# A change to a kernel

A Trainium2 kernel in raw Bass. Each change is traced through the code before it is run; then its result is given, and at the end why.

## The inputs

From the reference program:

~~~python
kernel_name = 'mk_flamingo_gated_d2_seqx_r8_d65f54'
~~~

The reference program's inputs, by name, type and shape:

~~~text
x: float32 [4, 256, 256]
ctx_2048: float32 [4, 256, 256]
pos_BxS2: int32 [4, 256]
itok_BxS_4096_4607: int32 [4, 256]
mask_Bx1xS2_ff0: float32 [4, 1, 256]
g_xattn: float32 [2]
g_ffn: float32 [2]
L0_ffn_norm_w: float32 [256]
L0_ffn_gate_w: float32 [32, 256]
L0_ffn_w13: float32 [32, 256, 256]
L0_ffn_w2: float32 [32, 128, 256]
L0_ffn_shared_gate_w: float32 [256, 128]
L0_ffn_shared_up_w: float32 [256, 128]
L0_ffn_shared_down_w: float32 [128, 256]
L1_xattn_Wq: float32 [2048, 256]
L1_xattn_Wk: float32 [512, 256]
L1_xattn_Wv: float32 [512, 256]
L1_xattn_Wo: float32 [256, 2048]
L1_xattn_q_norm_w: float32 [128]
L1_xattn_k_norm_w: float32 [128]
L1_ffn_gate_w: float32 [8, 256]
L1_ffn_expert_fc1: float32 [8, 176, 256]
L1_ffn_expert_fc2: float32 [8, 176, 256]
L1_ffn_expert_proj: float32 [8, 256, 176]
L1_ffn_shared_fc1: float32 [704, 256]
L1_ffn_shared_fc2: float32 [704, 256]
L1_ffn_shared_proj: float32 [256, 704]
L1_ffn_shared_gate_w: float32 [1, 256]
~~~

## The kernel

This version passes the check below. Parts that the changes do not touch are left out, as marked.

~~~python
from contextlib import ExitStack
import concourse.bass as bass
from concourse import mybir
ALU = mybir.AluOpType
ACT = mybir.ActivationFunctionType
F32 = mybir.dt.float32
F32R = mybir.dt.float32r
BF16 = mybir.dt.bfloat16
I32 = mybir.dt.int32
U32 = mybir.dt.uint32
AX = mybir.AxisListType.X
P = 128
B, S, D = 4, 256, 256
TOK = B * S
NT = TOK // P
TPB = S // P
DK = D // P
# ... lines 18 to 21 left out
HEADS, KVH, HD = 16, 4, 128
REP = HEADS // KVH
SCALE = float(1.0 / (HD ** 0.5))
ROT = HD // 2
# ... lines 26 to 30 left out
MAGIC = 12582912.0
# ... lines 32 to 40 left out
def newton_rsqrt(dve, link, y, v, t):
    newton_seed(dve, link, y, v)
    for _ in range(3):
        newton_iteration(dve, link, y, v, t)
def layer_norm_stats(dve, link, x, st):
    for i in range(NT):
        ins = dve.bn_stats(st.six[:, i, :], x[:, i, :])
    link(ins)
    for i in range(NT):
        ins = dve.bn_aggr(st.mv[:, i, :], st.six[:, i, :])
    link(ins)
    link(dve.tensor_scalar(st.var[:, :], st.mv[:, :, 1], 1e-5, None, ALU.add))
    newton_rsqrt(dve, link, st.rstd[:, :], st.var[:, :], st.tmp[:, :])
def chain(engine, sem):
    n = [0]
    def link(ins):
        n[0] += 1
        ins.then_inc(sem, 1)
        engine.wait_ge(sem, n[0])
    return link
class Stats:
    def __init__(self, sb, tag):
        self.six = sb(tag + "_six", [P, NT, 6], F32)
        self.mv = sb(tag + "_mv", [P, NT, 2], F32)
        self.var = sb(tag + "_var", [P, NT], F32)
        self.tmp = sb(tag + "_tmp", [P, NT], F32)
        self.rstd = sb(tag + "_rstd", [P, NT], F32)
def tiled(dram):
    return dram.rearrange("(i p) d -> p i d", p=P)
def fp8_round(dve, link, q, y, c, scale):
    link(dve.tensor_scalar(y, y, scale, FP8_MAX, ALU.mult, ALU.min))
    link(dve.tensor_scalar(y, y, -FP8_MAX, None, ALU.max))
    link(dve.tensor_scalar(c.bitcast(U32), y.bitcast(U32), 0x7F800000, None, ALU.bitwise_and))
    link(dve.tensor_scalar(c, c, 2.0 ** -6, 1.5 * 2.0 ** 20, ALU.max, ALU.mult))
    link(dve.tensor_tensor(y, y, c, ALU.add))
    link(dve.tensor_tensor(q, y, c, ALU.subtract))
def stage_a(nc, k, a):
    with ExitStack() as scope:
        sb = lambda n, s, d: scope.enter_context(nc.sbuf_tensor(n, s, d))
        sem = lambda n: scope.enter_context(nc.semaphore(n))
        st = Stats(sb, "a")
# ... lines 82 to 86 left out
        zq = sb("a_zq", [P, NT, D], BF16)
        cq = sb("a_cq", [P, NT, D], BF16)
# ... lines 89 to 120 stand in the diff
            sp.dma_start(k.X[:, :, :], tiled(a["x"])).then_inc(x_in, 16)
            sp.dma_start(ctx[:, :, :], tiled(a["ctx"])).then_inc(ctx_in, 16)
            sp.wait_ge(zero_ready, 1)
            rows = k.xbuf.rearrange("(n p r) d -> n p (r d)", p=P, r=8)
            for n in range(SLOTS // (8 * P)):
                sp.dma_start(rows[n], k.zeros[:, :]).then_inc(filled, 16)
# ... lines 127 to 147 stand in the diff
        @block.gpsimd
        def _(pool):
            link = chain(pool, pool_step)
            pool.memset(k.zeros[:, :], 0.0).then_inc(zero_ready, 1)
            pool.memset(k.ident[:, :], 0.0)
            pool.memset(k.identb[:, :], 0.0)
            pool.memset(k.tril[:, :], 1.0)
            pool.memset(k.half_pi[:, :], float(3.141592653589793 / 2))
            link(pool.memset(k.onesb[:, :], 1.0))
            for m in (k.ident, k.identb):
# ... lines 158 to 160 left out
                               base=0, pattern=[[1, P]], channel_multiplier=-1)
            pool.iota(k.expert_id[:, :], pattern=[[1, E0]], base=0, channel_multiplier=0,
# ... lines 163 to 179 stand in the diff
            pe.wait_ge(ctx_in, 16)
            for n in range(4):
                for t in range(4):
# ... lines 183 to 190 stand in the diff
                    ins = pe.transpose(turned[c][:, i * P:(i + 1) * P], zq[:, i, c * P:(c + 1) * P], k.identb[:, :])
                ins.then_inc(zq_turned, 1)
            pe.wait_ge(zqT_ready, 2)
            pe.wait_ge(zq_ready, 2)
            for i in range(NT):
                if i == 0:
                    pe.wait_ge(ctxT_ready, 4)
                out = banks[i // 2][:, (i % 2) * D:(i % 2) * D + D]
                for c in range(DK):
                    ins = pe.matmul(out, zqT[:, c, i * P:(i + 1) * P], cq[:, TPB * (i // TPB) + c, :], start=(c == 0), stop=(c == DK - 1))
                ins.then_inc(product, 1)
        @block.vector
        def _(dve):
            link = chain(dve, dve_step)
            dve.wait_ge(x_in, 16)
            layer_norm_stats(dve, link, k.X, st)
            for i in range(NT):
                ins = dve.tensor_scalar(z[:, i, :], k.X[:, i, :], st.mv[:, i, 0:1], st.rstd[:, i:i + 1], ALU.subtract, ALU.mult)
            link(ins)
# ... lines 210 to 227 stand in the diff
            link(dve.tensor_scalar(qscale[:, :], qscale[:, :], FP8_MAX, None, ALU.mult))
            fp8_round(dve, link, zq[:, :, :], z[:, :, :], grid[:, :, :], qscale[:, 0:1])
# ... lines 230 to 235 left out
            dve.wait_ge(mask_in, 16)
            link(dve.scalar_tensor_tensor(undo[:, 0:1], undo[:, 0:1], undo[:, 1:2], k.tg[:, 0:1], ALU.mult, ALU.mult))
            for i in range(NT):
                ins = dve.scalar_tensor_tensor(k.X[:, i, :], mask[:, i // TPB, :], k.tg[:, 0:1], k.X[:, i, :], ALU.mult, ALU.add)
            link(ins)
            for i in range(NT):
                dve.wait_ge(product, 2 * (i // 2) + 2)
                ins = dve.scalar_tensor_tensor(k.X[:, i, :], banks[i // 2][:, (i % 2) * D:(i % 2) * D + D], undo[:, 0:1], k.X[:, i, :], ALU.mult, ALU.add)
            ins.then_inc(x1_ready, 1)
# ... lines 245 to 247 left out
def stage_b_route(nc, k, a):
    with ExitStack() as scope:
        sb = lambda n, s, d: scope.enter_context(nc.sbuf_tensor(n, s, d))
        sem = lambda n: scope.enter_context(nc.semaphore(n))
        st = Stats(sb, "b")
        rms = sb("b_rms", [P, NT], F32)
        h = sb("b_h", [P, NT, D], F32)
        hT = sb("b_hT", [P, DK, TOK], F32)
# ... lines 256 to 262 left out
        top_id = sb("b_top_id", [P, NT, 8], U32)
# ... lines 264 to 269 left out
        send = sb("b_send", [P, NT * TOP0], U32)
        rel = sb("b_rel", [P, NT, TOP0], F32)
# ... lines 272 to 283 stand in the diff
        shared_up, gate_ready, hidden_ready, shared_out, logits_ready = (
            sem("b_" + n) for n in ("shared_up", "gate_ready", "hidden_ready", "shared_out", "logits_ready"))
        added, attention_in, wkv_in = sem("b_added"), sem("attention_in"), sem("b_wkv_in")
        block = scope.enter_context(nc.Block())
        @block.sync
        def _(sp):
            sp.dma_start(normw[:, :], a["norm_w"].partition_broadcast(P)).then_inc(loaded, 16)
            sp.dma_start(gateT[:, :, :], a["gateT"].rearrange("(c p) e -> p c e", p=P)).then_inc(loaded, 16)
# ... lines 292 to 297 stand in the diff
            for j in range(NB):
                load_expert(sp, k, a, j, j)
            sp.wait_ge(attention_in, 32)
        @block.gpsimd
        def _(pool):
            pool.wait_ge(send_ready, 1)
            for i in range(NT):
                for j in range(TOP0):
                    n = i * TOP0 + j
                    pool.indirect_dma_start(k.xbuf, bass.IndirectOffsetOnAxis(ap=send[:, n:n + 1], axis=0), h[:, i, :], None,
                                            bounds_check=SLOTS - 1, oob_is_err=False).then_inc(sent, 16)
            pool.wait_ge(sent, 16 * NT * TOP0)
        @block.scalar
        def _(act):
# ... lines 312 to 321 stand in the diff
                act.wait_ge(shared_up, half + 1)
                act.activation(sgate[:, half * 512:half * 512 + 512], banks[2 * half][:, :], ACT.Silu).then_inc(gate_ready, 1)
            for n in range(2 * NT):
                act.wait_ge(ctx_done, n + 1)
                act.activation(k.ctx_kv[:, n // 2, 2 * (n % 2):2 * (n % 2) + 2, :].rearrange("p g d -> p (g d)"), banks[4 + n % 2][:, :], ACT.Copy).then_inc(ctx_copied, 1)
# ... lines 327 to 329 left out
            square(NT * KVH - 2)
            square(NT * KVH - 1)
        @block.tensor
        def _(pe):
            pe.wait_ge(h_ready, 1)
            for n in range(4):
                for t in range(4):
# ... lines 337 to 342 stand in the diff
                for c in range(DK):
                    ins = pe.matmul(banks[6][:, i * E0:(i + 1) * E0], hT[:, c, i * P:(i + 1) * P], gateT[:, c, :], start=(c == 0), stop=(c == DK - 1))
            ins.then_inc(logits_done, 1)
            for half in range(2):
                for bank, w in ((banks[2 * half], sgw), (banks[2 * half + 1], suw)):
                    for c in range(DK):
                        ins = pe.matmul(bank[:, :], w[:, c, :], hT[:, c, half * 512:half * 512 + 512], start=(c == 0), stop=(c == DK - 1))
                ins.then_inc(shared_up, 1)
            pe.wait_ge(chosen_ready, 1)
            for j in range(NT - 1):
                pe.matmul(banks[7][:, (j + 1) * E0:NT * E0], k.onesb[:, :],
                          chosen[:, j, :].unsqueeze(1).to_broadcast([P, NT - 1 - j, E0]), start=(j == 0), stop=False, skip_group_check=True)
            pe.matmul(banks[7][:, 0:NT * E0], k.tril[:, :], chosen[:, :, :].rearrange("p i e -> p (i e)"),
                      start=False, stop=True, skip_group_check=True).then_inc(pos_done, 1)
            pe.wait_ge(hidden_ready, 2)
            for i in range(NT):
                ins = pe.matmul(banks[i // 2][:, (i % 2) * D:(i % 2) * D + D], hidden[:, i * P:(i + 1) * P], sdw[:, :], start=True, stop=True)
# ... lines 360 to 365 stand in the diff
                for c in range(DK):
                    ins = pe.matmul(banks[4 + n % 2][:, :], k.ctxT[:, c, (n // 2) * P:(n // 2 + 1) * P],
# ... lines 368 to 370 left out
        def _(dve):
            link = chain(dve, dve_step)
            layer_norm_stats(dve, link, k.X, st)
            for i in range(NT):
                ins = dve.tensor_scalar(k.Z[:, i, :], k.X[:, i, :], st.mv[:, i, 0:1], st.rstd[:, i:i + 1], ALU.subtract, ALU.mult)
            link(ins)
            link(dve.tensor_tensor(rms[:, :], st.rstd[:, :], st.rstd[:, :], ALU.mult))
            link(dve.tensor_tensor(st.var[:, :], rms[:, :], st.mv[:, :, 1], ALU.mult))
            link(dve.tensor_scalar(st.var[:, :], st.var[:, :], 1e-6, None, ALU.add))
            newton_rsqrt(dve, link, rms[:, :], st.var[:, :], st.tmp[:, :])
            dve.wait_ge(loaded, 5 * 16)
# ... lines 382 to 387 stand in the diff
                ins = dve.max(top[:, i, :], logits[:, i, :])
# ... lines 389 to 394 left out
            for i in range(NT):
                ins = dve.tensor_tensor(onehot[:, i], k.expert_id[:, :].unsqueeze(1).to_broadcast([P, TOP0, E0]),
                                        idf[:, i, :].unsqueeze(2).to_broadcast([P, TOP0, E0]), ALU.is_equal)
            link(ins)
            with nc.allow_low_precision("a sum of at most one 1 is exact"):
                dve.tensor_reduce(chosen[:, :, :], onehot[:, :, :, :].rearrange("p i k e -> p i e k"), AX, ALU.add).then_inc(chosen_ready, 1)
            dve.tensor_tensor(rel[:, :, :], top[:, :, 0:TOP0], top[:, :, 0:1].to_broadcast([P, NT, TOP0]), ALU.subtract).then_inc(rel_ready, 1)
            dve.wait_ge(pos_done, 1)
            dve.wait_ge(chosen_ready, 1)
            for i in range(NT):
                ins = dve.tensor_tensor(onehot[:, i], onehot[:, i],
                                        banks[7][:, i * E0:(i + 1) * E0].unsqueeze(1).to_broadcast([P, TOP0, E0]), ALU.mult)
            link(ins)
            link(dve.tensor_reduce(place[:, :, :], onehot[:, :, :, :], AX, ALU.add))
            link(dve.tensor_scalar(over[:, :, :], place[:, :, :], CAP - 0.5, float(SKIP), ALU.is_ge, ALU.mult))
            link(dve.tensor_scalar(slotf[:, :, :], place[:, :, :], CAP - 1.0, None, ALU.min))
            link(dve.scalar_tensor_tensor(slotf[:, :, :], idf[:, :, :], float(CAP), slotf[:, :, :], ALU.mult, ALU.add))
            dve.tensor_copy(k.fetch[:, :].rearrange("p (i k) -> p i k", k=TOP0), slotf[:, :, :])
            dve.tensor_tensor(send[:, :].rearrange("p (i k) -> p i k", k=TOP0), slotf[:, :, :], over[:, :, :], ALU.add).then_inc(send_ready, 1)
            dve.wait_ge(exp_ready, 1)
            link(dve.tensor_reduce(rel_sum[:, :], rel[:, :, :], AX, ALU.add))
            link(dve.reciprocal(rel_sum[:, :], rel_sum[:, :]))
            link(dve.tensor_tensor(k.share[:, :, :], rel[:, :, :], rel_sum[:, :].unsqueeze(2).to_broadcast([P, NT, TOP0]), ALU.mult))
            for half in range(2):
                dve.wait_ge(gate_ready, half + 1)
                dve.tensor_tensor(hidden[:, half * 512:half * 512 + 512], banks[2 * half + 1][:, :], sgate[:, half * 512:half * 512 + 512], ALU.mult).then_inc(hidden_ready, 1)
            for n in range(NT // 2):
# ... lines 422 to 430 stand in the diff
def stage_b_experts(nc, k, a):
    with ExitStack() as scope:
        sb = lambda n, s, d: scope.enter_context(nc.sbuf_tensor(n, s, d))
        sem = lambda n: scope.enter_context(nc.semaphore(n))
# ... lines 435 to 437 left out
        gate = [sb(f"egate_{j}", [P, CAP], F32) for j in range(2)]
# ... lines 439 to 445 stand in the diff
        x_landed = [sem(f"e_x_landed{j}") for j in range(NB)]
# ... lines 447 to 449 left out
        block = scope.enter_context(nc.Block())
# ... lines 451 to 463 left out
        def _(sp):
            def step(e, j, r):
                at_least(sp, x_turned, e - NB + 1)
                sp.dma_start(x[j][:, :, :], xrows[e]).then_inc(x_landed[j], 16)
                if not isinstance(r, int) or r > 0:
                    sp.wait_ge(up_done, e - NB + 1)
                    sp.wait_ge(down_done, e - NB + 1)
                    load_expert(sp, k, a, e, j)
                    store(e - NB, j)
            def store(e, j):
                sp.wait_ge(y_ready, e + 1)
                sp.dma_start(yrows[e], y[j][:, :, :]).then_inc(stored[j], 16)
            rounds(sp, step)
            for j in range(NB):
                store(E0 - NB + j, j)
            for j in range(NB):
# ... lines 480 to 485 stand in the diff
                if j == 0:
                    at_least(pool, ctx_step, i * 4)
                    pool.tensor_tensor(ctx_c[:, :, :], x, table(k.cos_c, 0, HD), ALU.mult).then_inc(ctx_step, 1)
                elif j == 1:
                    pool.tensor_tensor(ctx_s[:, :, 0:ROT], x[:, :, ROT:HD], table(k.sin_c, 0, ROT), ALU.mult)
                    pool.tensor_tensor(ctx_s[:, :, ROT:HD], x[:, :, 0:ROT], table(k.sin_c, ROT, HD), ALU.mult).then_inc(ctx_step, 1)
                elif j == 2:
                    pool.wait_ge(ctx_step, i * 4 + 2)
                    pool.tensor_tensor(ctx_c[:, :, :], ctx_c[:, :, :], ctx_s[:, :, :], ALU.add).then_inc(ctx_step, 1)
                else:
                    pool.wait_ge(ctx_step, i * 4 + 3)
                    pool.tensor_tensor(x, ctx_c[:, :, :], k.ctx_rstd[:, bass.ds(i * KVH, KVH)].unsqueeze(2).to_broadcast([P, KVH, HD]), ALU.mult)\
                        .then_inc(ctx_step, 1)
# ... lines 499 to 504 left out
        def _(pe):
            def turn(e, j, r):
# ... lines 507 to 525 left out
            def step(e, j, r):
                if j < NB - 1:
                    turn(e + 1, j + 1, r)
                elif not isinstance(r, int) or r < ROUNDS - 1:
                    turn(e + 1, 0, r + 1)
# ... lines 531 to 533 left out
            turn(0, 0, 0)
# ... lines 535 to 537 left out
        def _(act):
            def step(e, j, r):
                act.wait_ge(x_turned, e + 1)
                at_least(act, up_done, e - 1)
                act.activation(xT[j % 2][:, :, :].rearrange("p c s -> p (c s)"), turned[j % 2][:, :], ACT.Copy).then_inc(xT_ready, 1)
                act.wait_ge(up_done, e + 1)
                at_least(act, hid_ready, e - 1)
                act.activation(gate[j % 2][:, :], up[j % 2][:, 0:CAP], ACT.Silu).then_inc(gate_ready, 1)
# ... lines 546 to 551 stand in the diff
                    dve.wait_ge(stored[j], 16 * r)
                dve.tensor_copy(y[j][:, :, :].rearrange("p n d -> p (n d)"), down[j % 2][:, :]).then_inc(y_ready, 1)
            def step(e, j, r):
                dve.wait_ge(gate_ready, e + 1)
                at_least(dve, down_done, e - 1)
                dve.tensor_tensor(hid[j % 2][:, :], up[j % 2][:, CAP:2 * CAP], gate[j % 2][:, :], ALU.mult).then_inc(hid_ready, 1)
                if j > 0:
                    out_copy(e - 1, j - 1, r)
                elif not isinstance(r, int) or r > 0:
                    out_copy(e - 1, NB - 1, r - 1)
            rounds(dve, step)
            out_copy(E0 - 1, NB - 1, ROUNDS - 1)
def stage_b_combine(nc, k):
# ... lines 565 to 574 stand in the diff
                pool.indirect_dma_start(got[:, n, :], None, k.ybuf, bass.IndirectOffsetOnAxis(ap=k.fetch[:, n:n + 1], axis=0),
                                        bounds_check=SLOTS - 1, oob_is_err=False).then_inc(fetched[n // TOP0], 16)
        @block.vector
        def _(dve):
            link = chain(dve, dve_step)
            for i in range(NT):
                dve.wait_ge(fetched[i], 16 * TOP0)
# ... lines 582 to 609 stand in the diff
            for half in range(2):
                for c in range(DK):
                    act.wait_ge(z_turned, 2 * half + c + 1)
                    act.activation(k.zT[:, c, half * 512:half * 512 + 512], banks[2 * half + c][:, :], ACT.Copy)
UNITS = B * KVH
# ... lines 615 to 626 left out
def stage_c(nc, k):
    with ExitStack() as scope:
        sb = lambda n, s, d: scope.enter_context(nc.sbuf_tensor(n, s, d))
        sem = lambda n: scope.enter_context(nc.semaphore(n))
# ... lines 631 to 653 left out
        m.v_lo, m.sq_done, m.newton_step, m.rstd_ready = sem("t_v_lo"), sem("t_sq_done"), sem("t_newton_step"), sem("t_rstd_ready")
# ... lines 655 to 663 left out
        block = scope.enter_context(nc.Block())
        @block.sync
        def _(sp):
            def stage(n):
                at_least(sp, m.proj_done, 3 * n)
                b = n // KVH
                sp.dma_start(zs[:, :, :], k.zT[:, :, bass.ds(b * S, S)]).then_inc(m.staged, 16)
# ... lines 671 to 684 left out
        def _(pe):
# ... lines 686 to 699 left out
            def turn(n, j):
# ... lines 701 to 782 left out
        def _(act):
# ... lines 784 to 814 left out
            def exp(n, t):
# ... lines 816 to 819 left out
                act.activation(prob[t % 4][:, :], score_bank[t % 2][:, :], ACT.Exp, bias=neg_max[:, t % 4:t % 4 + 1], accum_out=total[:, t % 4:t % 4 + 1]).then_inc(m.exp_done, 1)
# ... lines 821 to 868 left out
        def _(dve):
            def newton(n, part):
                count = [NEWTON * n + (0, 6, 9)[part]]
                def link(ins):
                    count[0] += 1
                    ins.then_inc(m.newton_step, 1)
                    dve.wait_ge(m.newton_step, count[0])
# ... lines 876 to 881 left out
                if part == 2:
                    dve.tensor_scalar(nw_y[:, TPB:ROWS], nw_y[:, TPB:ROWS], SCALE, None, ALU.mult).then_inc(m.rstd_ready, 1)
            def turned_lo(n, par, j):
                dve.wait_ge(m.t_hi, 3 * n + j + 1)
                hi, lo = (kT[par][0][:, :], kT[par][1][:, :]) if j == 0 else (qT[par][0][:, j - 1, :], qT[par][1][:, j - 1, :])
                dve.tensor_tensor(lo, turn_bank[:, :], hi.bitcast(F32), ALU.subtract).then_inc(m.t_lo, 1)
# ... lines 888 to 906 left out
            def accumulate(n, r):
# ... lines 908 to 911 left out
                dve.scalar_tensor_tensor(x, out_bank[:, 0:D], k.tg[:, 2:3], x, ALU.mult, ALU.add).then_inc(m.acc_done, 1)
# ... lines 913 to 946 left out
        def _(pool):
            def rope(n, j):
# ... lines 949 to 965 left out
                pool.tensor_tensor(rope_s[:, 0:w, ROT:HD], x[:, :, 0:ROT], s1, ALU.mult).then_inc(m.rope_step, 1)
                pool.wait_ge(m.rope_step, R + 1)
                pool.tensor_tensor(roped_x[j][:, :, :], rope_c[:, 0:w, :], rope_s[:, 0:w, :], ALU.add).then_inc(m.roped, 1)
            def values_lo(n, par):
                pool.wait_ge(m.v_hi, n + 1)
                pool.tensor_tensor(V[par][1][:, 0:TPB, :], ctx_values(n), V[par][0][:, 0:TPB, :].bitcast(F32), ALU.subtract)
                pool.tensor_tensor(V[par][1][:, TPB:4, :], raw_kv[:, :, HD:2 * HD], V[par][0][:, TPB:4, :].bitcast(F32), ALU.subtract).then_inc(m.v_lo, 1)
            def scale(n, j):
                R = 3 * n + j
                pool.wait_ge(m.rstd_ready, n + 1)
# ... lines 976 to 999 left out
def stage_d_route(nc, k, a):
    with ExitStack() as scope:
        sb = lambda n, s, d: scope.enter_context(nc.sbuf_tensor(n, s, d))
        sem = lambda n: scope.enter_context(nc.semaphore(n))
        st = Stats(sb, "r")
        z = sb("r_z", [P, NT, D], F32)
        zT = sb("r_zT", [P, DK, TOK], F32)
# ... lines 1007 to 1016 left out
        banks = [scope.enter_context(nc.psum_tensor(f"r_ps{i}", [P, 512], F32)) for i in range(4)]
        logit_bank = scope.enter_context(nc.psum_tensor("r_psl", [P, 512], F32))
        share_bank = scope.enter_context(nc.psum_tensor("r_pss", [P, 1024], BF16))
        loaded, dve_step, z_ready, z_turned, zT_ready, logits_done, rel_ready, exp_ready, share_ready, share_turned = (
            sem("r_" + n) for n in ("loaded", "dve_step", "z_ready", "z_turned", "zT_ready", "logits_done", "rel_ready", "exp_ready", "share_ready", "share_turned"))
        block = scope.enter_context(nc.Block())
        @block.sync
        def _(sp):
            sp.dma_start(router[:, :, :], a["router"].rearrange("(c p) e -> p c e", p=P)).then_inc(loaded, 16)
            sp.dma_start(k.sel[:, :], a["sel"]).then_inc(loaded, 16)
        @block.tensor
        def _(pe):
            for half in range(2):
                pe.wait_ge(z_ready, 4 * half + 4)
                for c in range(DK):
                    for t in range(4):
                        ins = pe.transpose(banks[2 * half + c][:, t * P:(t + 1) * P], z[:, 4 * half + t, c * P:(c + 1) * P], k.ident[:, :])
                    ins.then_inc(z_turned, 1)
            pe.wait_ge(zT_ready, 4)
            pe.wait_ge(loaded, 32)
            for i in range(NT):
                for c in range(DK):
                    ins = pe.matmul(logit_bank[:, i * RT:(i + 1) * RT], zT[:, c, i * P:(i + 1) * P], router[:, c, :], start=(c == 0), stop=(c == DK - 1))
            ins.then_inc(logits_done, 1)
            pe.wait_ge(share_ready, 1)
            for i in range(NT):
                ins = pe.transpose(share_bank[0:PARTS * RT, i * P:(i + 1) * P], share[:, i].rearrange("p n e -> p (n e)"), k.identb[:, :])
            ins.then_inc(share_turned, 1)
        @block.scalar
        def _(act):
            for half in range(2):
                for c in range(DK):
                    act.wait_ge(z_turned, 2 * half + c + 1)
                    act.activation(zT[:, c, half * 512:half * 512 + 512], banks[2 * half + c][:, :], ACT.Copy).then_inc(zT_ready, 1)
            act.wait_ge(zT_ready, 4)
            act.activation(k.zh[:, :, :], zT[:, :, :], ACT.Copy).then_inc(zT_ready, 1)
            act.wait_ge(rel_ready, 1)
            act.activation(prob[:, :, :], prob[:, :, :], ACT.Exp).then_inc(exp_ready, 1)
            act.wait_ge(share_turned, 1)
            act.activation(k.shareT[:, :], share_bank[0:PARTS * RT, :], ACT.Copy)
        @block.vector
        def _(dve):
            link = chain(dve, dve_step)
            layer_norm_stats(dve, link, k.X, st)
            for i in range(NT):
                dve.tensor_scalar(z[:, i, :], k.X[:, i, :], st.mv[:, i, 0:1], st.rstd[:, i:i + 1], ALU.subtract, ALU.mult).then_inc(z_ready, 1)
# ... lines 1063 to 1092 left out
def stage_d(nc, k, a):
    with ExitStack() as scope:
        sb = lambda n, s, d: scope.enter_context(nc.sbuf_tensor(n, s, d))
        sem = lambda n: scope.enter_context(nc.semaphore(n))
# ... lines 1097 to 1111 left out
        block = scope.enter_context(nc.Block())
# ... lines 1113 to 1120 left out
        def _(sp):
            def load(f, p):
                at_least(sp, m.w_lo, f - 1)
                sp.dma_start(fc[p][:, :], a["fc"][f]).then_inc(landed[p], 16)
                sp.dma_start(pr[p][:, :], a["projT"][f]).then_inc(landed[p], 16)
            over_tiles(sp, load)
        @block.tensor
        def _(pe):
# ... lines 1129 to 1162 left out
        def _(act):
# ... lines 1164 to 1168 left out
            def half_step(f, half):
# ... lines 1170 to 1172 left out
                act.activation(act_x[half][:, :], h1[half][:, :], ACT.Silu).then_inc(m.silu_done, 1)
                act.wait_ge(m.weighted, H + 1)
                at_least(act, m.proj_done, H - 1)
                act.activation(hid[half][0][:, :], act_x[half][:, :], ACT.Copy).then_inc(m.hid_hi, 1)
# ... lines 1177 to 1184 left out
        def _(pool):
            def step(f, p):
                pool.wait_ge(m.w_hi, f + 1)
                pool.tensor_tensor(fcs[p][1][:, :], fc[p][:, :], fcs[p][0][:, :].bitcast(F32), ALU.subtract)
                pool.tensor_tensor(prs[p][1][:, :], pr[p][:, :], prs[p][0][:, :].bitcast(F32), ALU.subtract).then_inc(m.w_lo, 1)
            over_tiles(pool, step)
        @block.vector
        def _(dve):
            def step(f, p):
                for half in range(2):
                    H = 2 * f + half
                    x = act_x[half][:, :]
                    dve.wait_ge(m.silu_done, H + 1)
                    dve.wait_ge(m.h2_done, H + 1)
                    dve.tensor_tensor(x, h2[:, :], x, ALU.mult).then_inc(m.gated, 1)
                    dve.wait_ge(m.gated, H + 1)
                    dve.tensor_tensor(x, spread[:, :], x, ALU.mult).then_inc(m.weighted, 1)
                    dve.wait_ge(m.hid_hi, H + 1)
                    dve.tensor_tensor(hid[half][1][:, :], x, hid[half][0][:, :].bitcast(F32), ALU.subtract).then_inc(m.hid_lo, 1)
            over_tiles(dve, step)
            dve.wait_ge(m.proj_done, 2 * FTILES)
            for j in range(4):
                pair = k.X[:, 2 * j:2 * j + 2, :].rearrange("p i d -> p (i d)")
                dve.scalar_tensor_tensor(pair, y[j][:, :], k.tg[:, 3:4], pair, ALU.mult, ALU.add).then_inc(m.x_done, 1)
def build(nc, a, out):
    with ExitStack() as scope:
        sb = lambda n, s, d: scope.enter_context(nc.sbuf_tensor(n, s, d))
        k = Ctx()
        k.X = sb("X", [P, NT, D], F32)
        k.ident = sb("ident", [P, P], F32)
# ... lines 1215 to 1217 left out
        k.half_pi = sb("half_pi", [P, 1], F32)
        k.expert_id = sb("expert_id", [P, E0], F32)
        k.tg = sb("tg", [P, 4], F32)
        k.cos_q, k.sin_q = sb("cos_q", [P, NT, HD], F32), sb("sin_q", [P, NT, HD], F32)
        k.cos_k, k.sin_k = sb("cos_k", [P, NT, HD], F32), sb("sin_k", [P, NT, HD], F32)
        k.wq = sb("wq", [P, DK, HEADS * HD], F32)
# ... lines 1224 to 1239 stand in the diff
            k.share = moe.enter_context(nc.sbuf_tensor("share", [P, NT, TOP0], F32))
# ... lines 1241 to 1250 stand in the diff
            k.sel = sb("sel", [PARTS * RT, FTILES * P], BF16)
            k.shareT = sb("shareT", [PARTS * RT, TOK], BF16)
# ... lines 1253 to 1255 left out
def stage_out(nc, k, out):
    with ExitStack() as scope:
        stored = scope.enter_context(nc.semaphore("stored"))
        block = scope.enter_context(nc.Block())
        @block.sync
        def _(sp):
            sp.dma_start(tiled(out), k.X[:, :, :]).then_inc(stored, 16)
            sp.wait_ge(stored, 16)
# ... lines 1264 to 1305 left out
~~~

## The check

Each version is built for the chip and then run in the instruction-level simulator with its race detector on. The run must end, and the outputs must be finite and agree with the reference within bounds. A version can fail by a data race, a semaphore race, a deadlock, NaN or inf, wrong values, a read of memory that it has not written, or a refusal by the build. The simulator fills memory that was never written with NaN and refuses most reads of bytes that still belong to an earlier tile.

## Change 1, to the kernel above

~~~diff
--- before.py
+++ after.py
@@ -89,32 +89,18 @@
         zqT = sb("a_zqT", [P, DK, TOK], BF16)
         mask = sb("a_mask", [P, B, D], F32)
         gates = sb("a_gates", [P, 4], F32)
-        posi = sb("a_posi", [2 * NT, P], I32)
-        posf = sb("a_posf", [2 * NT, P], F32)
-        post = sb("a_post", [P, 2 * NT], F32)
-        invf = sb("a_invf", [P, ROT], F32)
-        ang = sb("a_ang", [P, 2 * NT, ROT], F32)
-        turn = sb("a_turn", [P, 2 * NT, ROT], F32)
-        sin = sb("a_sin", [P, 2 * NT, ROT], F32)
-        cos = sb("a_cos", [P, 2 * NT, ROT], F32)
-        qw = sb("a_qw", [P, HD], F32)
-        kw = sb("a_kw", [P, HD], F32)
-        nqw = sb("a_nqw", [P, ROT], F32)
-        nkw = sb("a_nkw", [P, ROT], F32)
         amax = sb("a_amax", [P, 2], F32)
         gmax = sb("a_gmax", [P, 2], F32)
         qscale = sb("a_qscale", [P, 2], F32)
         undo = sb("a_undo", [P, 2], F32)
         banks = [scope.enter_context(nc.psum_tensor(f"a_ps{i}", [P, 512], F32)) for i in range(4)]
         turned = [scope.enter_context(nc.psum_tensor(f"a_pt{i}", [P, TOK], BF16)) for i in range(2)]
-        pospsum = scope.enter_context(nc.psum_tensor("a_pp", [P, 512], F32))
-        x_in, ctx_in, small_in, gates_in, norm_in, mask_in = (sem(n) for n in ("x_in", "ctx_in", "small_in", "gates_in", "norm_in", "mask_in"))
+        x_in, ctx_in, gates_in, mask_in = (sem(n) for n in ("x_in", "ctx_in", "gates_in", "mask_in"))
         filled = sem("a_filled")
         dve_step, pool_step = sem("a_dve_step"), sem("a_pool_step")
         ident_ready, zero_ready, max_local, max_global = (sem(n) for n in ("ident_ready", "zero_ready", "max_local", "max_global"))
         gates_ready, zq_ready, zq_turned, zqT_ready = (sem(n) for n in ("gates_ready", "zq_ready", "zq_turned", "zqT_ready"))
-        ctx_turned, ctxT_ready, product, pos_ready, pos_turned = (sem(n) for n in ("ctx_turned", "ctxT_ready", "product", "pos_ready", "pos_turned"))
-        angle_ready, trig_ready, x1_ready, weights_ready = (sem(n) for n in ("angle_ready", "trig_ready", "x1_ready", "a_weights_ready"))
+        ctx_turned, ctxT_ready, product, x1_ready = (sem(n) for n in ("ctx_turned", "ctxT_ready", "product", "x1_ready"))
         block = scope.enter_context(nc.Block())
         @block.sync
         def _(sp):
@@ -127,21 +113,13 @@
             sp.wait_ge(filled, 16 * (SLOTS // (8 * P)))
         @block.scalar
         def _(act):
-            act.dma_start(posi[0:NT, :], a["pos_ctx"].rearrange("(j p) -> j p", p=P)).then_inc(small_in, 16)
-            act.dma_start(posi[NT:2 * NT, :], a["pos_draft"].rearrange("(j p) -> j p", p=P)).then_inc(small_in, 16)
-            act.dma_start(invf[:, :], a["inv_freq"].partition_broadcast(P)).then_inc(small_in, 16)
             act.dma_start(gates[:, 0:4], a["gates"].partition_broadcast(P)).then_inc(gates_in, 16)
-            act.dma_start(qw[:, :], a["q_norm_w"].partition_broadcast(P)).then_inc(norm_in, 16)
-            act.dma_start(kw[:, :], a["k_norm_w"].partition_broadcast(P)).then_inc(norm_in, 16)
             act.dma_start(mask[:, :, :], a["mask"].partition_broadcast(P)).then_inc(mask_in, 16)
             act.wait_ge(gates_in, 16)
             act.activation(k.tg[:, :], gates[:, :], ACT.Tanh).then_inc(gates_ready, 1)
             for n in range(4):
                 act.wait_ge(ctx_turned, n + 1)
                 act.activation(k.ctxT[:, n // 2, (n % 2) * 512:(n % 2) * 512 + 512], banks[n][:, :], ACT.Copy).then_inc(ctxT_ready, 1)
-            act.wait_ge(angle_ready, 1)
-            act.activation(sin[:, :, :], ang[:, :, :], ACT.Sin).then_inc(trig_ready, 1)
-            act.activation(cos[:, :, :], turn[:, :, :], ACT.Sin, bias=k.half_pi[:, 0:1], scale=-1.0).then_inc(trig_ready, 1)
             for c in range(DK):
                 act.wait_ge(zq_turned, c + 1)
                 act.activation(zqT[:, c, :], turned[c][:, :], ACT.Copy).then_inc(zqT_ready, 1)
@@ -163,17 +141,6 @@
                       allow_small_or_imprecise_dtypes=True).then_inc(ident_ready, 1)
             pool.wait_ge(max_local, 1)
             pool.partition_all_reduce(gmax[:, :], amax[:, :], P, bass.bass_isa.ReduceOp.max).then_inc(max_global, 1)
-            pool.wait_ge(norm_in, 32)
-            link(pool.tensor_scalar(nqw[:, :], qw[:, ROT:HD], -1.0, None, ALU.mult))
-            link(pool.tensor_scalar(nkw[:, :], kw[:, ROT:HD], -1.0, None, ALU.mult))
-            pool.wait_ge(trig_ready, 2)
-            for table_c, table_s, w, nw, j in ((k.cos_c, k.sin_c, kw, nkw, 0), (k.cos_k, k.sin_k, kw, nkw, NT), (k.cos_q, k.sin_q, qw, nqw, NT)):
-                c, s = cos[:, j:j + NT, :], sin[:, j:j + NT, :]
-                bc = lambda v: v.unsqueeze(1).to_broadcast([P, NT, ROT])
-                pool.tensor_tensor(table_c[:, :, 0:ROT], c, bc(w[:, 0:ROT]), ALU.mult)
-                pool.tensor_tensor(table_c[:, :, ROT:HD], c, bc(w[:, ROT:HD]), ALU.mult)
-                pool.tensor_tensor(table_s[:, :, 0:ROT], s, bc(nw[:, :]), ALU.mult)
-                pool.tensor_tensor(table_s[:, :, ROT:HD], s, bc(w[:, 0:ROT]), ALU.mult)
         @block.tensor
         def _(pe):
             pe.wait_ge(ident_ready, 1)
@@ -183,8 +150,6 @@
                     i = 4 * (n % 2) + t
                     ins = pe.transpose(banks[n][:, t * P:(t + 1) * P], ctx[:, i, (n // 2) * P:(n // 2) * P + P], k.ident[:, :])
                 ins.then_inc(ctx_turned, 1)
-            pe.wait_ge(pos_ready, 1)
-            pe.transpose(pospsum[:, 0:2 * NT], posf[:, :], k.ident[0:2 * NT, 0:2 * NT]).then_inc(pos_turned, 1)
             pe.wait_ge(zq_ready, 1)
             for c in range(DK):
                 for i in range(NT):
@@ -210,18 +175,6 @@
             dve.tensor_reduce(amax[:, 0:1], z[:, :, :], mybir.AxisListType.XY, ALU.max, apply_absolute_value=True)
             dve.wait_ge(ctx_in, 16)
             dve.tensor_reduce(amax[:, 1:2], ctx[:, :, :], mybir.AxisListType.XY, ALU.max, apply_absolute_value=True).then_inc(max_local, 1)
-            dve.wait_ge(small_in, 3 * 16)
-            dve.tensor_copy(posf[:, :], posi[:, :]).then_inc(pos_ready, 1)
-            dve.wait_ge(pos_turned, 1)
-            link(dve.tensor_copy(post[:, :], pospsum[:, 0:2 * NT]))
-            link(dve.tensor_tensor(ang[:, :, :], post[:, :].unsqueeze(2).to_broadcast([P, 2 * NT, ROT]),
-                                   invf[:, :].unsqueeze(1).to_broadcast([P, 2 * NT, ROT]), ALU.mult))
-            link(dve.tensor_scalar(turn[:, :, :], ang[:, :, :], 0.15915494309189535, MAGIC, ALU.mult, ALU.add))
-            link(dve.tensor_scalar(turn[:, :, :], turn[:, :, :], MAGIC, None, ALU.subtract))
-            for part in (6.28125, 0.0019340515136718750, 1.2556659146389280e-06):
-                link(dve.scalar_tensor_tensor(ang[:, :, :], turn[:, :, :], -part, ang[:, :, :], ALU.mult, ALU.add))
-            link(dve.tensor_scalar(ang[:, :, :], ang[:, :, :], 3.1415925, -3.1415925, ALU.min, ALU.max))
-            dve.tensor_scalar(turn[:, :, :].bitcast(U32), ang[:, :, :].bitcast(U32), 0x7FFFFFFF, None, ALU.bitwise_and).then_inc(angle_ready, 1)
             dve.wait_ge(max_global, 1)
             link(dve.tensor_scalar(gmax[:, :], gmax[:, :], 1e-12, None, ALU.max))
             link(dve.reciprocal(qscale[:, :], gmax[:, :]))
@@ -272,12 +225,20 @@
         rel_sum = sb("b_rel_sum", [P, NT], F32)
         sgate = sb("b_sgate", [P, TOK], F32)
         hidden = sb("b_hidden", [P, TOK], F32)
-        ctx_sq = sb("b_ctx_sq", [P, NT * KVH, HD], F32)
-        ctx_ssq = sb("b_ctx_ssq", [P, NT * KVH], F32)
-        ctx_tmp = sb("b_ctx_tmp", [P, NT * KVH], F32)
+        ctx_sq = sb("b_ctx_sq", [P, NT * KVH, HD], BF16)
+        posi = sb("b_posi", [2 * NT, P], I32)
+        posf = sb("b_posf", [2 * NT, P], F32)
+        post = sb("b_post", [P, 2 * NT], F32)
+        invf = sb("b_invf", [P, ROT], F32)
+        ang = sb("b_ang", [P, 2 * NT, ROT], F32)
+        turn = sb("b_turn", [P, 2 * NT, ROT], F32)
+        qw, kw = sb("b_qw", [P, HD], F32), sb("b_kw", [P, HD], F32)
+        nqw, nkw = sb("b_nqw", [P, ROT], F32), sb("b_nkw", [P, ROT], F32)
         banks = [scope.enter_context(nc.psum_tensor(f"b_ps{i}", [P, 512], F32)) for i in range(8)]
         ctx_done, ctx_copied, ctx_sq_done = sem("b_ctx_done"), sem("b_ctx_copied"), sem("b_ctx_sq_done")
         loaded, dve_step = sem("b_loaded"), sem("b_dve_step")
+        small_in, pos_ready, pos_turned, pos_read, angle_ready, trig_ready = (
+            sem("b_" + n) for n in ("small_in", "pos_ready", "pos_turned", "pos_read", "angle_ready", "trig_ready"))
         h_ready, h_turned, hT_ready, logits_done, chosen_ready, pos_done = (
             sem("b_" + n) for n in ("h_ready", "h_turned", "hT_ready", "logits_done", "chosen_ready", "pos_done"))
         rel_ready, exp_ready, send_ready, sent = (sem("b_" + n) for n in ("rel_ready", "exp_ready", "send_ready", "sent"))
@@ -292,6 +253,11 @@
             for w, n in ((sgw, "shared_gate"), (suw, "shared_up")):
                 sp.dma_start(w[:, :, :], a[n].rearrange("(c p) f -> p c f", p=P)).then_inc(loaded, 16)
             sp.dma_start(sdw[:, :], a["shared_down"]).then_inc(loaded, 16)
+            sp.dma_start(posi[0:NT, :], a["pos_ctx"].rearrange("(j p) -> j p", p=P)).then_inc(small_in, 16)
+            sp.dma_start(posi[NT:2 * NT, :], a["pos_draft"].rearrange("(j p) -> j p", p=P)).then_inc(small_in, 16)
+            sp.dma_start(invf[:, :], a["inv_freq"].partition_broadcast(P)).then_inc(small_in, 16)
+            sp.dma_start(qw[:, :], a["q_norm_w"].partition_broadcast(P)).then_inc(small_in, 16)
+            sp.dma_start(kw[:, :], a["k_norm_w"].partition_broadcast(P)).then_inc(small_in, 16)
             sp.dma_start(k.wkv[:, :, :], a["wkvT"].rearrange("(c p) n -> p c n", p=P)).then_inc(wkv_in, 16)
             sp.dma_start(k.wq[:, :, :], a["wqT"].rearrange("(c p) n -> p c n", p=P)).then_inc(attention_in, 16)
             sp.dma_start(k.wo[:, :].rearrange("p (h n) -> p h n", n=D), a["woT"].rearrange("(h p) n -> p h n", p=P)).then_inc(attention_in, 16)
@@ -312,10 +278,13 @@
             def square(g):
                 if g % 2 == 0:
                     act.wait_ge(ctx_copied, g // 2 + 1)
-                act.activation(ctx_sq[:, g, :], k.ctx_kv[:, g // KVH, g % KVH, 0:HD], ACT.Square, accum_out=ctx_ssq[:, g:g + 1]).then_inc(ctx_sq_done, 1)
+                act.activation(ctx_sq[:, g, :], k.ctx_kv[:, g // KVH, g % KVH, 0:HD], ACT.Square, accum_out=k.ctx_ssq[:, g:g + 1]).then_inc(ctx_sq_done, 1)
             for n in range(4):
                 act.wait_ge(h_turned, n + 1)
                 act.activation(hT[:, n // 2, (n % 2) * 512:(n % 2) * 512 + 512], banks[n][:, :], ACT.Copy).then_inc(hT_ready, 1)
+            act.wait_ge(angle_ready, 1)
+            act.activation(ang[:, :, :], ang[:, :, :], ACT.Sin).then_inc(trig_ready, 1)
+            act.activation(turn[:, :, :], turn[:, :, :], ACT.Sin, bias=k.half_pi[:, 0:1], scale=-1.0).then_inc(trig_ready, 1)
             act.wait_ge(rel_ready, 1)
             act.activation(rel[:, :, :], rel[:, :, :], ACT.Exp).then_inc(exp_ready, 1)
             for half in range(2):
@@ -337,6 +306,8 @@
                     i = 4 * (n % 2) + t
                     ins = pe.transpose(banks[n][:, t * P:(t + 1) * P], h[:, i, (n // 2) * P:(n // 2) * P + P], k.ident[:, :])
                 ins.then_inc(h_turned, 1)
+            pe.wait_ge(pos_ready, 1)
+            pe.transpose(banks[5][:, 0:2 * NT], posf[:, :], k.ident[0:2 * NT, 0:2 * NT]).then_inc(pos_turned, 1)
             pe.wait_ge(hT_ready, 4)
             pe.wait_ge(loaded, 5 * 16)
             for i in range(NT):
@@ -360,6 +331,7 @@
                 if i % 2 == 1:
                     ins.then_inc(shared_out, 1)
             pe.wait_ge(wkv_in, 16)
+            pe.wait_ge(pos_read, 1)
             for n in range(2 * NT):
                 if n >= 2:
                     pe.wait_ge(ctx_copied, n - 1)
@@ -382,6 +354,19 @@
             for i in range(NT):
                 ins = dve.scalar_tensor_tensor(h[:, i, :], k.Z[:, i, :], rms[:, i:i + 1], normw[:, :], ALU.mult, ALU.mult)
             ins.then_inc(h_ready, 1)
+            dve.wait_ge(small_in, 5 * 16)
+            dve.tensor_copy(posf[:, :], posi[:, :]).then_inc(pos_ready, 1)
+            dve.wait_ge(pos_turned, 1)
+            dve.tensor_copy(post[:, :], banks[5][:, 0:2 * NT]).then_inc(pos_read, 1)
+            dve.wait_ge(pos_read, 1)
+            link(dve.tensor_tensor(ang[:, :, :], post[:, :].unsqueeze(2).to_broadcast([P, 2 * NT, ROT]),
+                                   invf[:, :].unsqueeze(1).to_broadcast([P, 2 * NT, ROT]), ALU.mult))
+            link(dve.tensor_scalar(turn[:, :, :], ang[:, :, :], 0.15915494309189535, MAGIC, ALU.mult, ALU.add))
+            link(dve.tensor_scalar(turn[:, :, :], turn[:, :, :], MAGIC, None, ALU.subtract))
+            for part in (6.28125, 0.0019340515136718750, 1.2556659146389280e-06):
+                link(dve.scalar_tensor_tensor(ang[:, :, :], turn[:, :, :], -part, ang[:, :, :], ALU.mult, ALU.add))
+            link(dve.tensor_scalar(ang[:, :, :], ang[:, :, :], 3.1415925, -3.1415925, ALU.min, ALU.max))
+            dve.tensor_scalar(turn[:, :, :].bitcast(U32), ang[:, :, :].bitcast(U32), 0x7FFFFFFF, None, ALU.bitwise_and).then_inc(angle_ready, 1)
             dve.wait_ge(logits_done, 1)
             link(dve.tensor_copy(logits[:, :, :].rearrange("p i e -> p (i e)"), banks[6][:, 0:NT * E0]))
             for i in range(NT):
@@ -422,9 +407,16 @@
                 dve.wait_ge(shared_out, n + 1)
                 pair = k.Z[:, 2 * n:2 * n + 2, :].rearrange("p i d -> p (i d)")
                 dve.tensor_tensor(pair, pair, banks[n][:, :], ALU.add).then_inc(added, 1)
-            dve.wait_ge(ctx_sq_done, NT * KVH)
-            link(dve.tensor_scalar(ctx_ssq[:, :], ctx_ssq[:, :], 1.0 / HD, 1e-6, ALU.mult, ALU.add))
-            newton_rsqrt(dve, link, k.ctx_rstd[:, :], ctx_ssq[:, :], ctx_tmp[:, :])
+            link(dve.tensor_scalar(nqw[:, :], qw[:, ROT:HD], -1.0, None, ALU.mult))
+            link(dve.tensor_scalar(nkw[:, :], kw[:, ROT:HD], -1.0, None, ALU.mult))
+            dve.wait_ge(trig_ready, 2)
+            for table_c, table_s, w, nw, j in ((k.cos_c, k.sin_c, kw, nkw, 0), (k.cos_k, k.sin_k, kw, nkw, NT), (k.cos_q, k.sin_q, qw, nqw, NT)):
+                c, s = turn[:, j:j + NT, :], ang[:, j:j + NT, :]
+                bc = lambda v: v.unsqueeze(1).to_broadcast([P, NT, ROT])
+                dve.tensor_tensor(table_c[:, :, 0:ROT], c, bc(w[:, 0:ROT]), ALU.mult)
+                dve.tensor_tensor(table_c[:, :, ROT:HD], c, bc(w[:, ROT:HD]), ALU.mult)
+                dve.tensor_tensor(table_s[:, :, 0:ROT], s, bc(nw[:, :]), ALU.mult)
+                dve.tensor_tensor(table_s[:, :, ROT:HD], s, bc(w[:, 0:ROT]), ALU.mult)
 def load_expert(sp, k, a, e, j):
     sp.dma_start(k.w13[j][:, :, :], a["w13"].rearrange("e (c p) f -> e p c f", p=P)[e]).then_inc(k.w_landed[j], 16)
     sp.dma_start(k.w2[j][:, :], a["w2"][e]).then_inc(k.w_landed[j], 16)
@@ -439,7 +431,7 @@
         hid = [sb(f"ehid_{j}", [P, CAP], F32) for j in range(2)]
         y = [sb(f"ey_{j}", [P, 2, D], F32) for j in range(NB)]
         ctx_c, ctx_s = sb("ctx_c", [P, KVH, HD], F32), sb("ctx_s", [P, KVH, HD], F32)
-        ctx_step = sem("e_ctx_step")
+        ctx_step, dve_step, rstd_ready = sem("e_ctx_step"), sem("e_dve_step"), sem("e_rstd_ready")
         turned = [scope.enter_context(nc.psum_tensor(f"eturn{i}", [P, 512], F32)) for i in range(2)]
         up = [scope.enter_context(nc.psum_tensor(f"eup{i}", [P, 512], F32)) for i in range(2)]
         down = [scope.enter_context(nc.psum_tensor(f"edown{i}", [P, 512], F32)) for i in range(2)]
@@ -480,6 +472,7 @@
                 sp.wait_ge(stored[j], 16 * ROUNDS)
         @block.gpsimd
         def _(pool):
+            pool.wait_ge(rstd_ready, 1)
             def ctx_keys(j, i):
                 x = k.ctx_kv[:, bass.ds(i, 1), :, 0:HD].rearrange("p o g d -> p (o g) d")
                 table = lambda t, lo, hi: t[:, bass.ds(i, 1), lo:hi].to_broadcast([P, KVH, hi - lo])
@@ -546,6 +539,10 @@
             rounds(act, step)
         @block.vector
         def _(dve):
+            link = chain(dve, dve_step)
+            link(dve.tensor_scalar(k.ctx_ssq[:, :], k.ctx_ssq[:, :], 1.0 / HD, 1e-6, ALU.mult, ALU.add))
+            newton_rsqrt(dve, link, k.ctx_rstd[:, :], k.ctx_ssq[:, :], k.ctx_tmp[:, :])
+            dve.tensor_copy(k.ctx_tmp[:, 0:1], k.ctx_rstd[:, 0:1]).then_inc(rstd_ready, 1)
             def out_copy(e, j, r):
                 dve.wait_ge(down_done, e + 1)
                 if not isinstance(r, int) or r > 0:
@@ -565,10 +562,14 @@
     with ExitStack() as scope:
         sb = lambda n, s, d: scope.enter_context(nc.sbuf_tensor(n, s, d))
         sem = lambda n: scope.enter_context(nc.semaphore(n))
+        st = Stats(sb, "c")
         got = sb("c_got", [P, NT * TOP0, D], F32)
+        z = sb("c_z", [P, NT, D], F32)
+        banks = [scope.enter_context(nc.psum_tensor(f"c_ps{i}", [P, 512], F32)) for i in range(4)]
         fetched = [sem(f"c_fetched{i}") for i in range(NT)]
-        dve_step = sem("c_dve_step")
+        dve_step, z_ready, z_turned = sem("c_dve_step"), sem("c_z_ready"), sem("c_z_turned")
         block = scope.enter_context(nc.Block())
+        HALF = NT // 2
         @block.gpsimd
         def _(pool):
             for n in range(NT * TOP0):
@@ -582,28 +583,21 @@
                 for j in range(TOP0):
                     link(dve.scalar_tensor_tensor(k.Z[:, i, :], got[:, i * TOP0 + j, :], k.share[:, i, j:j + 1], k.Z[:, i, :], ALU.mult, ALU.add))
                 link(dve.scalar_tensor_tensor(k.X[:, i, :], k.Z[:, i, :], k.tg[:, 1:2], k.X[:, i, :], ALU.mult, ALU.add))
-def stage_c_norm(nc, k):
-    with ExitStack() as scope:
-        sb = lambda n, s, d: scope.enter_context(nc.sbuf_tensor(n, s, d))
-        sem = lambda n: scope.enter_context(nc.semaphore(n))
-        st = Stats(sb, "n")
-        z = sb("n_z", [P, NT, D], F32)
-        banks = [scope.enter_context(nc.psum_tensor(f"n_ps{i}", [P, 512], F32)) for i in range(4)]
-        dve_step, z_ready, z_turned = sem("n_dve_step"), sem("n_z_ready"), sem("n_z_turned")
-        block = scope.enter_context(nc.Block())
-        @block.vector
-        def _(dve):
-            link = chain(dve, dve_step)
-            layer_norm_stats(dve, link, k.X, st)
-            for i in range(NT):
-                dve.tensor_scalar(z[:, i, :], k.X[:, i, :], st.mv[:, i, 0:1], st.rstd[:, i:i + 1], ALU.subtract, ALU.mult).then_inc(z_ready, 1)
+                link(dve.bn_stats(st.six[:, i, :], k.X[:, i, :]))
+                link(dve.bn_aggr(st.mv[:, i, :], st.six[:, i, :]))
+                if i % HALF == HALF - 1:
+                    tiles = slice(i + 1 - HALF, i + 1)
+                    link(dve.tensor_scalar(st.var[:, tiles], st.mv[:, tiles, 1], 1e-5, None, ALU.add))
+                    newton_rsqrt(dve, link, st.rstd[:, tiles], st.var[:, tiles], st.tmp[:, tiles])
+                    for t in range(i + 1 - HALF, i + 1):
+                        dve.tensor_scalar(z[:, t, :], k.X[:, t, :], st.mv[:, t, 0:1], st.rstd[:, t:t + 1], ALU.subtract, ALU.mult).then_inc(z_ready, 1)
         @block.tensor
         def _(pe):
             for half in range(2):
-                pe.wait_ge(z_ready, 4 * half + 4)
+                pe.wait_ge(z_ready, HALF * (half + 1))
                 for c in range(DK):
-                    for t in range(4):
-                        ins = pe.transpose(banks[2 * half + c][:, t * P:(t + 1) * P], z[:, 4 * half + t, c * P:(c + 1) * P], k.ident[:, :])
+                    for t in range(HALF):
+                        ins = pe.transpose(banks[2 * half + c][:, t * P:(t + 1) * P], z[:, HALF * half + t, c * P:(c + 1) * P], k.ident[:, :])
                     ins.then_inc(z_turned, 1)
         @block.scalar
         def _(act):
@@ -1224,16 +1218,19 @@
         k.wkv = sb("wkv", [P, DK, KVH * 2 * HD], F32)
         k.wo = sb("wo", [P, HEADS * D], F32)
         k.ctx_kv = sb("ctx_kv", [P, NT, KVH, 2 * HD], F32)
+        k.zT = sb("zT", [P, DK, TOK], F32)
         k.xbuf = nc.dram_tensor("xbuf", (SLOTS, D), F32, kind="Internal").ap()
         k.ybuf = nc.dram_tensor("ybuf", (SLOTS, D), F32, kind="Internal").ap()
         with ExitStack() as moe:
-            k.ctxT = moe.enter_context(nc.sbuf_tensor("ctxT", [P, DK, TOK], F32))
+            k.ctxT = k.zT
             k.cos_c = moe.enter_context(nc.sbuf_tensor("cos_c", [P, NT, HD], F32))
             k.sin_c = moe.enter_context(nc.sbuf_tensor("sin_c", [P, NT, HD], F32))
             stage_a(nc, k, a)
             k.w13 = [moe.enter_context(nc.sbuf_tensor(f"w13_{j}", [P, DK, 2 * FF0], F32)) for j in range(NB)]
             k.w2 = [moe.enter_context(nc.sbuf_tensor(f"w2_{j}", [P, D], F32)) for j in range(NB)]
             k.w_landed = [moe.enter_context(nc.semaphore(f"w_landed{j}")) for j in range(NB)]
+            k.ctx_ssq = moe.enter_context(nc.sbuf_tensor("ctx_ssq", [P, NT * KVH], F32))
+            k.ctx_tmp = moe.enter_context(nc.sbuf_tensor("ctx_tmp", [P, NT * KVH], F32))
             k.ctx_rstd = moe.enter_context(nc.sbuf_tensor("ctx_rstd", [P, NT * KVH], F32))
             k.Z = moe.enter_context(nc.sbuf_tensor("Z", [P, NT, D], F32))
             k.fetch = moe.enter_context(nc.sbuf_tensor("fetch", [P, NT * TOP0], U32))
@@ -1241,10 +1238,7 @@
             stage_b_route(nc, k, a)
             stage_b_experts(nc, k, a)
             stage_b_combine(nc, k)
-        with ExitStack() as attention:
-            k.zT = attention.enter_context(nc.sbuf_tensor("zT", [P, DK, TOK], F32))
-            stage_c_norm(nc, k)
-            stage_c(nc, k)
+        stage_c(nc, k)
         with ExitStack() as ffn:
             sb = lambda n, s, d: ffn.enter_context(nc.sbuf_tensor(n, s, d))
             k.zh, k.zl = sb("zh", [P, DK, TOK], F32R), sb("zl", [P, DK, TOK], F32R)
~~~

### Trace

1. Hunks in order.
 - Stage a loses the position, angle, sin/cos and norm-weight buffers, `pospsum` and their semaphores.
 - Stage a's scalar, gpsimd, tensor and vector blocks lose the work on them.
 - Route gains `posi` … `nkw`; `ctx_sq` becomes BF16; six `b_` semaphores appear.
 - SP gains five loads on `small_in`; ACT gains two Sin passes; PE gains a transpose into `banks[5]` and a wait on `pos_read`.
 - DVE gains the angle chain and the table multiplies, and loses the ctx rstd work.
 - Experts: DVE does ctx rstd and Pool waits on `rstd_ready`.
 - Combine absorbs `stage_c_norm`, by halves of four tiles.
 - Build: `zT` is allocated at the top and `k.ctxT = k.zT`; `ctx_ssq` and `ctx_tmp` move to the moe scope.

2. Stage a after removal. Do waits survive whose increments are gone? PE loses `pos_ready` together with its transpose. ACT loses `angle_ready`, Pool loses `norm_in` and `trig_ready`, and DVE loses `small_in` and `pos_turned`. The remaining printed waits (`ctx_turned`, `zq_turned`, `max_global`, `gates_in`, `mask_in` among them) keep their incrementers. `chain` counts its own calls, so fewer links shift nothing. `k.half_pi` is still filled by Pool. Lines 230 to 235 and 245 to 247 are left out.

3. Position load in route. `small_in` receives 5 × 16 = 80: two for `posi`, one each for `invf`, `qw` and `kw`. DVE does `wait_ge(small_in, 5 * 16)`, the full total, so every transfer has landed, which is the condition the Trainium skill's DMA page sets. Partitions 0–7 and 8–15 of `posi` are both written before `tensor_copy(posf, posi)`.

4. Transpose into bank 5. PE does the four h groups into banks 0–3, then `wait_ge(pos_ready, 1)`, then `transpose(banks[5][:, 0:2 * NT], posf, ident[0:16, 0:16])`. The shape is [16,128] to [128,16], fp32, inside a 2 KiB bank. DVE waits `pos_turned` 1, reads bank 5 and increments `pos_read`. Can a later PE write to bank 5 overtake that read? The first such write is the ctx product at n=1, `banks[4 + n % 2]`. `pe.wait_ge(pos_read, 1)` stands ahead of n=0. Between them PE prints writes only to banks 6, 0–3 and 7. The ctx product opens its own group in bank 5, whose old bits matter only if the start flag is missing. Its flag line is left out, but the same accumulation served bank 5 for n=3, 5, … already. PSUM's rule of no two engines in one bank and quadrant is kept by the two semaphores.

5. Angle chain. `post` is written, then DVE waits on its own `pos_read`, so the next read is ordered. Each step on `ang` and `turn` is linked. The last op writes `turn` from `ang` and increments `angle_ready`. ACT then runs Sin in place on `ang` and on `turn`, with identical input and output patterns. Could ACT overwrite `ang` while the masking op still reads it? `angle_ready` fires at that op's completion, which closes it. The range is clamped to ±3.1415925, and the cosine argument is π/2 − |a|.

6. Cycle hunt. ACT: four h copies, `angle_ready`, Sin twice, `rel_ready`, the rest. DVE: `h_ready`, `small_in`, `pos_ready`, `pos_turned`, `angle_ready`, `logits_done`, …, `trig_ready` 2 at the end. PE: `h_ready`, `pos_ready`, `hT_ready` 4, logits, …, `pos_read`. `logits_done` needs `hT_ready` 4, which ACT gives before it waits on `angle_ready`. `angle_ready` needs only PE's transpose, which comes before PE's `hT_ready` wait. `trig_ready` needs only `angle_ready`. No circle forms.

7. Tables. `c = turn[...]` is the cosine and `s = ang[...]` the sine, matching the old `cos`/`sin`. `nqw` and `nkw` are linked after `qw` and `kw` landed. The three destination pairs are the old ones, with j = 0, NT, NT. All operands are SBUF fp32 from partition 0, so the quadrant hazard on VectorE pairs cannot arise. The readers are Pool in the experts block and stage c, later blocks. That handover has no semaphore of its own; the block end stands between, as for `k.Z` and `k.zT` between stages. The Trainium skill does not say what a block's end does.

8. `ctx_sq` BF16. It is scratch; what counts is `accum_out=k.ctx_ssq`, still F32. The Trainium skill's activation-table page says the accumulator adds the fp32 results, so the sum keeps its precision. The destination is SBUF, so the narrow-write rule of PSUM is not touched. Does a builder check object to a narrow output here? The printed guard wraps a reduction stored in `chosen`; this sum is stored in F32.

9. ctx rstd. ACT fills all 32 columns in route (`square(NT*KVH - 2)` and `- 1` are the last two). The former `ctx_sq_done` wait is gone, but the reader moved into the next block. There `ctx_ssq` is scaled in place, linked, and the Newton steps are linked. `tensor_copy(k.ctx_tmp[:, 0:1], k.ctx_rstd[:, 0:1])` then increments `rstd_ready`. Pool waits for 1 before any context key, and `ctx_rstd` is first read at j==3. Does DVE wait on Pool anywhere first? No printed line before the rounds does.

10. Combine. Tiles i=0..2: the shares are linked into Z, X is linked, then `bn_stats` and `bn_aggr`, linked. At i=3, tiles = 0:4; var, Newton and z for t=0..3 bring `z_ready` to 4. At i=7, tiles = 4:8 bring it to 8. PE waits 4 then 8 and transposes z 0–3, then 4–7, into banks 0,1 and 2,3. `z_turned` goes 1..4 and ACT waits 1..4. X of a tile is final before its statistics, since the X update is linked. The z op of t=3 reads rstd after linked Newton steps; slices of the second half touch other columns. `newton_seed` is left out, but it takes access patterns as before.

11. The alias. `ctxT` is written in stage a (ACT), read by PE in route, and overwritten by ACT in combine, two blocks later. No printed line of experts or combine reads `ctxT`. Stage c's staging DMA reads `zT` after combine, as it formerly did after the norm block.

12. Space. Route changes by −8192 + 11072 = +2880 bytes: `ang` and `turn` 8192, posi/posf 1024, qw/kw 1024, the rest 832. The alias costs nothing in moe, since the old `ctxT` stood there. Stage c's peak is unchanged. The ffn stages gain 8192 bytes over a total that cannot be formed, but stages with moe buffers hold more. Combine adds z, 8192, with neither route's nor experts' scratch alive. PSUM: route keeps eight banks, combine uses four.

13. Weighing. No printed line yields a race, an unmet wait or an unwritten read. The riskiest new access is the reuse of bank 5 for positions, closed by `pe.wait_ge(pos_read, 1)`. Next is the in-place Sin, closed by `angle_ready`. Residual risk lies in unseen totals and the builder's view of the BF16 scratch. A pass is expected.

Verdict before the run: it passes the check (chance of passing: 88 in 100).

### Result

The version passed the check.

## Why change 1 passed

A near version deadlocked:

~~~text
DeadlockException: Deadlock detected!
simulate(): machine quiescent with 53 timeline(s) still parked — deadlock:
  core 0 I-449: parked on SemWait { wait: SyncWait { sync_type: semaphore, id: 127, ant_name: Some("b_ctx_done"), wait_mode: sem_ge_imm, wait_value: Some(1), wait_reg: None }, receive_overhead_ns: 8 }
  core 0 I-596: parked on SemWait { wait: SyncWait { sync_type: semaphore, id: 135, ant_name: Some("b_pos_read"), wait_mode: sem_ge_imm, wait_value: Some(1), wait_reg: None }, receive_overhead_ns: 29 }
[cut]
~~~

From that version to this one:

~~~diff
--- before.py
+++ after.py
@@ -358,5 +358,6 @@
             dve.tensor_copy(posf[:, :], posi[:, :]).then_inc(pos_ready, 1)
             dve.wait_ge(pos_turned, 1)
-            link(dve.tensor_copy(post[:, :], banks[5][:, 0:2 * NT]))
+            dve.tensor_copy(post[:, :], banks[5][:, 0:2 * NT]).then_inc(pos_read, 1)
+            dve.wait_ge(pos_read, 1)
             link(dve.tensor_tensor(ang[:, :, :], post[:, :].unsqueeze(2).to_broadcast([P, 2 * NT, ROT]),
                                    invf[:, :].unsqueeze(1).to_broadcast([P, 2 * NT, ROT]), ALU.mult))
~~~

The fragile place is `banks[5]`. PE transposes the positions into it, DVE copies them out to `post`, and PE later writes the same bank for the context products (`banks[4 + n % 2]`, first at n=1). `pe.wait_ge(pos_read, 1)` holds those products back, and it can pass only if something increments `pos_read`. The sole incrementing line is `dve.tensor_copy(post[:, :], banks[5][:, 0:2 * NT]).then_inc(pos_read, 1)`.

In the near version that copy stood inside `link(...)`, which increments and waits on DVE's chain semaphore `dve_step`. DVE went on, but `b_pos_read` stayed at 0. The message shows I-596 parked on `b_pos_read` for 1, likely PE ahead of its products, and I-449 parked on `b_ctx_done` for 1, likely ACT before the first context copy, which those products feed.

The new pair serves both waiters, PE and DVE: the increment releases PE once the copy is complete, and `dve.wait_ge(pos_read, 1)` replaces the wait that `link` gave DVE before `post` is read. That wait is needed: the Trainium skill's VectorE page says the DRAIN does not make a same-engine read-after-write safe. The deciding rule, from the code and the message, is that a waited count needs an incrementing instruction that does not itself depend on the wait.

On a chip. No chip run of this version is shown, and a pass in the simulator leaves that open.

The trace in hindsight. The forecast was right. Step 4 decided it: it followed bank 5 from the transpose through the DVE copy that "increments `pos_read`" to the PE wait ahead of n=0; step 6 then found no circle. Recounted: `small_in` 5 × 16 = 80; route +11072 − 8192 = 2880 bytes; `z_ready` 4, then 8; 32 columns of `ctx_ssq`. The pass settles, for the simulator, the doubts on space, the BF16 scratch and the handover at the block end. Steps 2, 4, 9 and 10 touched left-out lines: lines 230 to 235 and 245 to 247, the context product's flags, `newton_seed`.

To carry over. When a PSUM bank is lent to a new use and a later writer gets a new semaphore wait, find the instruction, at or after the read, that increments that very semaphore: here the reading one. A reader wrapped in a chain helper signals only the chain's own semaphore.
